# A change to a kernel

A Trainium2 kernel in raw Bass. Each change is traced through the code before it is run; then its result is given, and at the end why.

## The inputs

From the reference program:

~~~python
kernel_name = 'mk_xattn_ffn_d1_seqx_r2_69ca5d'
~~~

The reference program's inputs, by name, type and shape:

~~~text
x: float32 [1, 4096, 512]
ctx_768: float32 [1, 3202, 384]
mask_BxS_bf1: bool [1, 4096]
mask_BxS2_bf1: bool [1, 3202]
L0_xattn_Wq: float32 [512, 128]
L0_xattn_Wk: float32 [384, 128]
L0_xattn_Wv: float32 [384, 512]
L0_xattn_W_film_in: float32 [512, 1024]
L0_xattn_b_film_in: float32 [1024]
L0_xattn_W_film_out: float32 [512, 1024]
L0_xattn_b_film_out: float32 [1024]
L0_xattn_g_norm_in: float32 [512]
L0_xattn_b_norm_in: float32 [512]
L0_xattn_g_norm_out: float32 [512]
L0_xattn_b_norm_out: float32 [512]
L0_xattn_g_ffn: float32 [512]
L0_xattn_b_ffn: float32 [512]
L0_xattn_W1: float32 [512, 2048]
L0_xattn_b1: float32 [2048]
L0_xattn_W2: float32 [2048, 512]
L0_xattn_b2: float32 [512]
L0_xattn_log_dt: float32 [512]
L0_xattn_A_re: float32 [512, 64]
L0_xattn_A_im: float32 [512, 64]
L0_xattn_C_re: float32 [512, 64]
L0_xattn_C_im: float32 [512, 64]
L0_xattn_D_skip: float32 [512]
L0_xattn_mod_gate: float32 []
L0_ffn_w1: float32 [2048, 512]
L0_ffn_conv_w: float32 [2048, 1, 3]
L0_ffn_conv_b: float32 [2048]
L0_ffn_w2: float32 [512, 2048]
~~~

## The kernel

This version passes the check below. Parts that the changes do not touch are left out, as marked.

~~~python
import math
from contextlib import ExitStack
import numpy as np
import concourse.bass as bass
from concourse import mybir
F32 = mybir.dt.float32
BF16 = mybir.dt.bfloat16
F32R = mybir.dt.float32r
I32 = mybir.dt.int32
U8 = mybir.dt.uint8
ALU = mybir.AluOpType
ACT = mybir.ActivationFunctionType
AX = mybir.AxisListType
P = 128
T, D = 4096, 512
G, DV = 3202, 384
# ... lines 17 to 21 left out
TILES = T // P
# ... lines 23 to 25 left out
VC = DV // P
# ... lines 27 to 35 left out
BANK = 512
SCORE_CHUNKS = -(-G // BANK)
ROUND = 1.5 * 2 ** 23
def phase_scope(nc):
    scope = ExitStack()
    def sb(name, shape, dt=F32):
        return scope.enter_context(nc.sbuf_tensor(name, shape, dt))
    def ps(name, shape, dt=F32):
        return scope.enter_context(nc.psum_tensor(name, shape, dt))
# ... lines 45 to 48 left out
def after(m, b):
    return (m + 1, 0) if b else (m, 1)
def key_rows(h):
    at = h % 2 * 2 * DH
    return slice(at, at + DH), slice(at + DH, at + 2 * DH), slice(h * DH, (h + 1) * DH)
def prepare(nc, sem, const, a, KT, mean, dram, wide_rows):
    scope, sb, ps = phase_scope(nc)
# ... lines 56 to 65 left out
    with scope:
# ... lines 67 to 77 left out
        film = sb("film_prep", [P, VC, BANK])
        gate = sb("gate_prep", [P, 1])
        fb = sb("fb_prep", [P, 2, 8])
# ... lines 81 to 95 left out
        W = sb("W_prep", [P, LEVELS + 1, 2, PAIRS])
# ... lines 97 to 115 left out
        with nc.Block() as block:
            @block.sync
            def _(sp):
# ... lines 119 to 132 left out
                def load_ring(q):
                    if q >= 2:
                        sp.wait_ge(s["mp_done"], uses_to(q - 2))
                    if q in FILMS:
                        side, half = divmod(q // 2, 2)
# ... lines 138 to 144 left out
                def store_product(q):
                    sp.wait_ge(s["mp_read"], uses_to(q))
                    if q in FILMS:
                        side, half = divmod(q // 2, 2)
                        sp.dma_start(dram["wf_" + SIDES[side]][:, :, half * D:(half + 1) * D], film[:]).then_inc(s["film_stored"], 16)
                    else:
                        k = q // 2
                        sp.dma_start(dram["b1"][k * BANK:(k + 1) * BANK].unsqueeze(0), row[:, k % 2]).then_inc(s[f"row_stored{k % 2}"], 16)
                for j, name in enumerate(("A_re", "A_im", "C_re", "C_im")):
                    sp.dma_start(sc[:, j], a[name + "_pairs"]).then_inc(s["small_in"], 16)
                for e in range(2):
                    sp.dma_start(sc[NS * e:NS * (e + 1), 4], a["log_dt_pairs"][e, :].partition_broadcast(NS)).then_inc(s["small_in"], 16)
# ... lines 157 to 159 left out
                sp.dma_start(gate[:], a["mod_gate"].partition_broadcast(P)).then_inc(s["film_rows_in"], 16)
                for k, side in enumerate(SIDES):
                    sp.dma_start(fb[:, k], a["b_film_" + side].rearrange("(p e) -> p e", e=8)).then_inc(s["film_rows_in"], 16)
# ... lines 163 to 182 left out
                sp.wait_ge(s["fb_ready"], 1)
                sp.dma_start(dram["fb"].rearrange("j (p e) -> p j e", e=8), fb[:]).then_inc(s["fb_stored"], 16)
# ... lines 185 to 193 left out
            def _(pool):
# ... lines 195 to 220 left out
                pool.dma_start(dram["W"][:, :, :, :], W[:]).then_inc(s["tables_stored"], 16)
# ... lines 222 to 226 left out
            def _(dve):
# ... lines 228 to 289 left out
                def film_offsets():
# ... lines 291 to 293 left out
                    dve.sem_inc(s["fb_ready"], 1)
# ... lines 295 to 338 left out
                def factors():
# ... lines 340 to 354 left out
                    dve.sem_inc(s["root_wanted"], 1)
# ... lines 356 to 362 left out
                def first_root():
# ... lines 364 to 367 left out
                    dve.sem_inc(s["root_wanted"], 1)
                def second_root():
# ... lines 370 to 378 left out
                    dve.sem_inc(s["tables_ready"], 1)
# ... lines 380 to 415 left out
            def _(act):
# ... lines 417 to 437 left out
                def copy_product(q):
                    if q in FILMS:
                        if q:
                            act.wait_ge(s["film_stored"], 16 * (q // 2))
                        for c in range(VC):
                            u = bank_use(q, c)
                            act.wait_ge(s["mp_done"], u + 1)
                            nc.scalar.activation(film[:, c, :], mp[u % 2][:], ACT.Copy, scale=gate[:, 0:1]).then_inc(s["mp_read"], 1)
# ... lines 446 to 589 left out
    at = TABLE + VC * 2 * D
    return wide[:, at:at + D], wide[:, at + D:at + 2 * D]
def attention(nc, sem, block, const, a, KT, dram, wide, passed_on):
    scope, sb, ps = phase_scope(nc)
    ident, ones = const["ident"], const["ones"]
    with scope:
        ctx = sb("ctx", [P, GC, DV])
        hidden = wide[:, 2 * G:2 * G + -(-G // 4)].bitcast(I8)[:, 0:G]
        S = sb("S", [P, 2, H, G])
# ... lines 599 to 646 left out
        def _(sp):
# ... lines 648 to 654 left out
            sp.dma_start(mask8, a["mask2"].partition_broadcast(P)).then_inc(s["mask_in"], 16)
# ... lines 656 to 664 left out
            sp.wait_ge(s["e_used"], H * TILES + 2)
            film_in, (gain, offset) = film_in_of(wide), norm_in_of(wide)
            sp.dma_start(film_in, dram["wf_in"][:, :, :]).then_inc(passed_on["film_in"], 16)
            sp.dma_start(gain, a["g_norm_in"].partition_broadcast(P)).then_inc(passed_on["norm_in"], 16)
            sp.dma_start(offset, a["b_norm_in"].partition_broadcast(P)).then_inc(passed_on["norm_in"], 16)
        @block.gpsimd
        def _(pool):
# ... lines 672 to 676 left out
            def turn(n, b, last=False):
# ... lines 678 to 691 left out
                for j in range(SCORE_CHUNKS):
                    nc.gpsimd.tensor_tensor(S[:, b, 0, chunk(j)], S[:, b, 0, chunk(j)], S[:, b, 3, chunk(j)],
                                            ALU.add).then_inc(s["summed"], 1)
# ... lines 695 to 700 left out
        def _(dve):
# ... lines 702 to 711 left out
            def segments(n, b, h):
                dve.wait_ge(s["score_copied"], GROUPS * n + SCORE_CHUNKS * (pair_of(h) + 1) + 2)
                dve.sem_inc(s["passed"], 1)
# ... lines 715 to 752 left out
            def check(n, b):
                dve.wait_ge(s["flags_copied"], n + 1)
                dve.sem_inc(s["passed"], 1)
# ... lines 756 to 761 left out
                dve.sem_inc(s["tops_final"], 1)
# ... lines 763 to 776 left out
            dve.sem_inc(s["e_used"], 2)
# ... lines 778 to 791 left out
            dve.wait_ge(s["summed01"], SCORE_CHUNKS * TILES)
            for j in range(SCORE_CHUNKS):
                nc.vector.tensor_tensor(S[:, 1, 0, chunk(j)], S[:, 1, 0, chunk(j)], S[:, 1, 2, chunk(j)], ALU.add).then_inc(s["last_summed"], 1)
        @block.scalar
        def _(act):
            act.sem_inc(s["score_copied"], 2)
            act.sem_inc(s["turn_copied"], 2)
            act.sem_inc(s["u_stored"], 16)
            act.sem_inc(s["u_copied"], 1)
            def copy_scores(n, b, p, j):
                act.wait_ge(s["score_done"], GROUPS * n + SCORE_CHUNKS * p + j + 1)
# ... lines 803 to 828 left out
            def copy_turned(n, b, g):
                act.wait_ge(s["turned"], TURNS * n + g + 1)
# ... lines 831 to 838 left out
            def copy_context(n):
                act.wait_ge(s["times_done"], TURNS * (n + 1) + 2)
                act.sem_inc(s["passed"], 1)
                act.wait_ge(s["u_stored"], 16 * (n + 1))
                act.sem_inc(s["passed"], 1)
                nc.scalar.activation(u[:], up[:, 0:DV], ACT.Copy, scale=tmask[:, bass.ds(n, 1)]).then_inc(s["u_copied"], 1)
                act.wait_ge(s["u_copied"], n + 2)
                act.sem_inc(s["passed"], 1)
                act.dma_start(dram["u"][bass.ts(n, P), :], u[:]).then_inc(s["u_stored"], 16)
# ... lines 848 to 905 left out
            with act.Fori(0, STEADY // UNROLL) as i:
                for j in range(UNROLL):
                    turn(UNROLL * i + FIRST + j, (FIRST + j) % 2)
            for n in range(TILES - 1, TILES + 3):
                turn(n, n % 2)
        @block.tensor
        def _(pe):
            pe.sem_inc(s["times_done"], 2)
            def scores(n, b, p, j):
                if p == 0 and j == 0:
                    pe.wait_ge(s[f"q_in{b}"], 16 * 4 * ((n - b) // 2 + 1) if isinstance(n, int) else 16 * 2 * (n - b) + 16 * 4)
                if not isinstance(n, int) or n >= 2:
                    if p == 0:
                        pe.wait_ge(s["summed01"], SCORE_CHUNKS * (n - 2) + j + 1)
                        pe.wait_ge(s["summed02"], SCORE_CHUNKS * (n - 2) + j + 1)
                    else:
                        pe.wait_ge(s["summed"], SCORE_CHUNKS * (n - 2) + j + 1)
                pe.wait_ge(s["score_copied"], GROUPS * n + SCORE_CHUNKS * p + j + 1)
                w = chunk(j).stop - chunk(j).start
                for part in range(2):
                    for e, h in enumerate((1, 2) if p == 0 else (0, 3)):
                        at = slice(h % 2 * 2 * DH, (h % 2 + 1) * 2 * DH)
# ... lines 928 to 936 left out
            def turn_attention(n, b, g):
                if isinstance(n, int) and n == TILES - 1:
                    pe.wait_ge(s["last_summed"], g + 1)
                else:
                    pe.wait_ge(s["summed"], TURNS * n + g + 1)
# ... lines 942 to 946 left out
                last.then_inc(s["turned"], 1)
# ... lines 948 to 1007 left out
            with pe.Fori(0, STEADY // UNROLL) as i:
                for j in range(UNROLL):
                    turn(UNROLL * i + FIRST + j, (FIRST + j) % 2)
            for n in range(TILES - 1, TILES + 2):
                turn(n, n % 2)
    return s
def modulate(nc, sem, block, attended, const, a, W, root_table, powers, first_tables, X, dram, wide, passed_on):
    scope, sb, ps = phase_scope(nc)
    GP = PART // 2
    PIECE = 16
# ... lines 1018 to 1038 stand in the diff
        wg = early[:, 0:VC * D].rearrange("p (c n) -> p c n", c=VC)
        wb = early[:, VC * D:2 * VC * D].rearrange("p (c n) -> p c n", c=VC)
        fbg = early[:, 2 * VC * D:2 * VC * D + 2 * D]
        by_power = M.rearrange("p a b k w -> p (a b) (k w)").rearrange("p (a b) n -> p a b n", a=2)
        tp = [ps(f"mod_tp{k}", [P, VC, P]) for k in range(2)]
        fp = [ps(f"mod_film{k}", [P, 2, BANK]) for k in range(2)]
        x_by_channel = X[:].rearrange("p c d -> p (c d)").rearrange("p (d c) -> p d c", c=TILES)
        s = {n: sem("mod_" + n) for n in (
            "fb_in", "tables_in", "xin0", "xin1", "uin0", "uin1", "x_read", "u_turned", "uT_high", "uT_ready", "film_done", "film_read",
            "std_wanted", "std_ready", "signs_made", "fb_scaled", "fb_ready", "w_split")}
        @block.sync
        def _(sp):
            def load(m, b):
                n = 2 * m + b
                if n >= 2:
                    sp.wait_ge(s["u_turned"], n + 1)
                if n >= TILES - 4:
                    sp.wait_ge(attended["u_stored"], 16 * (n + 2))
# ... lines 1057 to 1081 stand in the diff
            pool.drain()
            pool.wait_ge(passed_on["norm_in"], 32)
            pool.wait_ge(s["fb_in"], 16)
            nc.gpsimd.tensor_tensor(fbg[0:2, D:2 * D], fb[:, 0:D], offset[0:2], ALU.mult)
            nc.gpsimd.tensor_tensor(fbg[0:2, 0:D], fb[:, 0:D], gain[0:2], ALU.mult)
            pool.drain()
            nc.gpsimd.tensor_tensor(fbg[0:2, D:2 * D], fbg[0:2, D:2 * D], fb[:, D:2 * D], ALU.add).then_inc(s["fb_scaled"], 1)
            pool.wait_ge(attended["turned"], SCORE_CHUNKS * TILES)
            pool.wait_ge(s["tables_in"], 32)
            g = nc.gpsimd
            once = W[:, LEVELS]
            for left, right, out in ((once, once, powers[:, 0]), (powers[:, 0], once, powers[:, 1]), (powers[:, 0], powers[:, 0], powers[:, 2])):
                for part in range(2):
                    g.tensor_tensor(by_power[:, 0, part], left[:, part], right[:, part], ALU.mult)
                    g.tensor_tensor(by_power[:, 1, part], left[:, part], right[:, 1 - part], ALU.mult)
                pool.drain()
                g.tensor_tensor(out[:, 0], by_power[:, 0, 0], by_power[:, 0, 1], ALU.subtract)
                g.tensor_tensor(out[:, 1], by_power[:, 1, 0], by_power[:, 1, 1], ALU.add)
                pool.drain()
            def step(Q, at, level, first, w, to):
                for part in range(2):
                    g.tensor_tensor(M[:, part, :, :, 0:w], Q[:, :, :, first:first + w],
                                    W[:, level, part, at].unsqueeze(1).unsqueeze(3).broadcast_to([P, 2, GP, w]), ALU.mult)
                pool.drain()
                g.tensor_tensor(Q[:, 0, :, to:to + w], M[:, 0, 0, :, 0:w], M[:, 1, 1, :, 0:w], ALU.subtract)
# ... lines 1107 to 1113 stand in the diff
                    pool.wait_ge(s["fb_ready"], 1)
                g.tensor_copy(Q[:, :, :, 0], root_table[:, :, at])
                pool.drain()
                step(Q, at, LEVELS, 0, 1, P)
                for level in range(LEVELS):
                    n = 1 << level
                    for first in range(0, n, PIECE):
                        step(Q, at, level, first, min(n, PIECE), n + first)
        @block.vector
        def _(dve):
            dve.sem_inc(s["x_read"], 2)
            def stats_of(m, b):
                dve.wait_ge(s[f"xin{b}"], 16 * (m + 1))
                nc.vector.bn_stats(stats[:, b], xt[:, b, :])
                dve.drain()
                nc.vector.bn_aggr(mv[:, b], stats[:, b]).then_inc(s["std_wanted"], 1)
            def low_u(m, b):
                dve.wait_ge(s["uT_high"], 2 * m + b + 1)
                nc.vector.tensor_tensor(uT[:, b, 1], tp[b][:, :, ::-1], uT[:, b, 0].bitcast(F32), ALU.subtract).then_inc(s["uT_ready"], 1)
            def film(m, b):
                n = 2 * m + b
                dve.wait_ge(s["std_ready"], n + 1)
                nc.vector.reciprocal(rstd[:, b:b + 1], rstd[:, b:b + 1])
                dve.wait_ge(s["film_done"], 2 * n + 1)
                nc.vector.scalar_tensor_tensor(part[:, b], xt[:, b], mv[:, b, 0:1], fp[b][:, 0, :], ALU.subtract, ALU.mult).then_inc(s["x_read"], 1)
                dve.drain()
                dve.wait_ge(s["film_done"], 2 * n + 2)
                nc.vector.scalar_tensor_tensor(x_by_channel[:, :, bass.ds(n, 1)], part[:, b].unsqueeze(2), rstd[:, b:b + 1], fp[b][:, 1, :].unsqueeze(2),
                                               ALU.mult, ALU.add).then_inc(s["film_read"], 1)
            every = [P, VC, D]
            dve.wait_ge(passed_on["norm_in"], 32)
            dve.wait_ge(passed_on["film_in"], 16)
            nc.vector.tensor_tensor(wg[:], wf[:, :, 0:D], gain[:].unsqueeze(1).broadcast_to(every), ALU.mult)
            nc.vector.tensor_tensor(wb[:], wf[:, :, 0:D], offset[:].unsqueeze(1).broadcast_to(every), ALU.mult)
            dve.drain()
            nc.vector.tensor_copy(wf_parts[:, 0, :, 0:D], wg[:])
            nc.vector.tensor_tensor(wb[:], wb[:], wf[:, :, D:2 * D], ALU.add)
            dve.drain()
            nc.vector.tensor_tensor(wf_parts[:, 1, :, 0:D], wg[:], wf_parts[:, 0, :, 0:D].bitcast(F32), ALU.subtract).then_inc(s["w_split"], 1)
            nc.vector.tensor_copy(wf_parts[:, 0, :, D:2 * D], wb[:])
            dve.drain()
            nc.vector.tensor_tensor(wf_parts[:, 1, :, D:2 * D], wb[:], wf_parts[:, 0, :, D:2 * D].bitcast(F32), ALU.subtract).then_inc(s["w_split"], 1)
# ... lines 1156 to 1174 stand in the diff
        def _(act):
            def root(m, b):
                act.wait_ge(s["std_wanted"], 2 * m + b + 1)
                nc.scalar.activation(rstd[:, b:b + 1], mv[:, b, 1:2], ACT.Sqrt, bias=eps2[:, 0:1], scale=1.0 + EPS).then_inc(s["std_ready"], 1)
            def high_u(m, b):
                act.wait_ge(s["u_turned"], 2 * m + b + 3)
                nc.scalar.activation(uT[:, b, 0], tp[b][:, :, ::-1], ACT.Copy).then_inc(s["uT_high"], 1)
            high_u(0, 0)
            act.wait_ge(s["signs_made"], 1)
            root(0, 0)
            with act.Fori(0, TILES // 2 - 1) as i:
                for b in range(2):
                    high_u(*after(i, b))
                    root(*after(i, b))
            high_u(TILES // 2 - 1, 1)
            root(TILES // 2 - 1, 1)
        @block.tensor
        def _(pe):
            pe.sem_inc(s["u_turned"], 2)
            pe.sem_inc(s["film_read"], 2)
            def turn_u(m, b):
                pe.wait_ge(s[f"uin{b}"], 16 * (m + 1))
                for c in range(VC):
                    last = nc.tensor.transpose(tp[b][:, c, :], u[:, b, c * P:(c + 1) * P], const["ident"][:])
                last.then_inc(s["u_turned"], 1)
            def film(m, b, first=False):
                n = 2 * m + b
                pe.wait_ge(s["uT_ready"], n + 1)
                pe.wait_ge(s["film_read"], n + 1)
                for half in range(2):
                    at = slice(half * D, (half + 1) * D)
                    if first:
                        pe.wait_ge(s["w_split"], half + 1)
                    for k, (x, w) in enumerate(((0, 0), (0, 1), (1, 0))):
                        for c in range(VC):
                            nc.tensor.matmul(fp[b][:, half, :], lhsT=uT[:, b, x, c, :], rhs=wf_parts[:, w, c, at], start=(k == 0 and c == 0), stop=False)
                    if first:
                        pe.wait_ge(s["fb_ready"], 1)
                    nc.tensor.matmul(fp[b][:, half, :], lhsT=minus_r[:], rhs=fb_parts[:, at], start=False, stop=True).then_inc(s["film_done"], 1)
            turn_u(0, 0)
            turn_u(0, 1)
            film(0, 0, first=True)
            with pe.Fori(0, TILES // 2 - 1) as i:
                for b in range(2):
                    turn_u(i + 1, b)
                    film(*after(i, b))
            film(TILES // 2 - 1, 1)
def film_of(wide):
    return wide[:, 0:VC * 2 * D].rearrange("p (c n) -> p c n", c=VC)
# ... lines 1224 to 1232 left out
LEVELS = 7
PAIRS = D // 2
CHUNKS = TILES
PART = 32
POWERS = 4
KROW = 2 * P
TABLE = 2 * (PART // 2) * (P + 1)
def s4d(nc, sem, const, a, W, root, powers, first_tables, X, dram, wide, passed_on):
    scope, sb, ps = phase_scope(nc)
    GP = PART // 2
    PARTS = D // PART
    RING = 4
    PIECE = 16
    SIDE = P // CHUNKS
    OUT = 4 * SIDE
    LOADS = 4
    AHEAD = 4
    UP = 2 * SIDE
    ROWS = GP // SIDE
    BLOCK = POWERS
# ... lines 1253 to 1259 stand in the diff
        R = M.rearrange("p a b c k w -> p (a b c k w)")
        turn = sb("s4_turn", [P, BLOCK, 2, 2, BOTH])
        hankel = sb("s4_hankel", [P, LOADS, SIDE, P])
        yT = sb("s4_yT", [P, 4, P])
        UT = yT.rearrange("p (h a) n -> p h a n", a=2)
        y = sb("s4_y", [P, CHUNKS, 2 * PART])
        Kz = sb("s4_Kz", [P, 2, ROWS, CHUNKS * SIDE + 2])
        Krow = sb("s4_Krow", [P, KROW])
        skip = sb("s4_skip", [P, PARTS])
# ... lines 1269 to 1275 left out
        s = {n: sem("s4_" + n) for n in (
            "skip_in", "row_set", "Kz_ready", "Q_ready", "turned", "QT_ready", "U_done", "UT_ready", "U_turned", "U_copied", "turn_ready",
            "K_done", "K_row", "K_stored", "h_in0", "h_in1", "h_in2", "h_in3", "h_used", "S_ready", "y_done", "yT_ready", "y_turned",
            "y_copied", "y_stored")}
        YG = PART // OUT
        HG = PART // SIDE
        TG = GP // 2
        UG = GP // UP
        def pairs(g):
            return slice(GP * g, GP * (g + 1))
        def both(G):
            return slice(BOTH * G, BOTH * (G + 1))
        with nc.Block() as block:
            @block.sync
            def _(sp):
# ... lines 1291 to 1297 left out
                def load(g, j):
# ... lines 1299 to 1301 left out
                    first = CHUNKS * (j % SIDE) + SIDE * (j // SIDE)
                    rows = dram["K"][g, first:first + SIDE, :]
                    skewed = bass.AP(tensor=rows.tensor, offset=rows.offset, ap=[[1, P], [KROW, SIDE], [1, P]])
                    sp.dma_start(hankel[:, j % LOADS], skewed).then_inc(s[f"h_in{j % LOADS}"], 16)
                for i in range(PARTS + 2):
                    g = i - 2
                    if g >= 0:
# ... lines 1309 to 1311 left out
                        if g % 2 == 0 and g:
                            sp.wait_ge(s["y_copied"], YG * g)
                            sp.dma_start(y_by_row[:, :, PART * (g - 2):PART * g], y[:]).then_inc(s["y_stored"], 16)
# ... lines 1315 to 1325 left out
                sp.dma_start(y_by_row[:, :, PART * (PARTS - 2):PART * PARTS], y[:]).then_inc(s["y_stored"], 16)
                sp.wait_ge(s["y_stored"], 16 * PARTS // 2)
            @block.gpsimd
            def _(pool):
# ... lines 1330 to 1333 left out
                def kernel_weights(g):
# ... lines 1335 to 1337 left out
                    for part in range(2):
                        for e in range(2):
                            at = slice(NS * e, NS * (e + 1))
# ... lines 1341 to 1345 left out
                def chunk_turn(G):
                    if G:
                        pool.wait_ge(s["S_ready"], 2 * G)
                    for to, source in ((turn[:, 0:1], W[:, LEVELS:]), (turn[:, 1:], powers)):
                        for part in range(2):
                            nc.gpsimd.tensor_copy(to[:, :, part, part], source[:, :, 0, both(G)])
                        nc.gpsimd.tensor_copy(to[:, :, 1, 0], source[:, :, 1, both(G)])
                        last = nc.gpsimd.tensor_scalar(to[:, :, 0, 1], source[:, :, 1, both(G)], -1.0, None, ALU.mult)
# ... lines 1354 to 1362 left out
            def _(dve):
                v = nc.vector
                def table(g):
                    b = g % RING
                    at = pairs(g)
                    def products(level, first, w, slot):
                        for part in range(2):
                            v.tensor_tensor(M[:, slot, part, :, :, 0:w], Q[b][:, :, :, first:first + w],
                                            W[:, level, part, at].unsqueeze(1).unsqueeze(3).broadcast_to([P, 2, GP, w]), ALU.mult)
                    def sums(to, w, slot):
                        v.tensor_tensor(Q[b][:, 0, :, to:to + w], M[:, slot, 0, 0, :, 0:w], M[:, slot, 1, 1, :, 0:w], ALU.subtract)
                        return v.tensor_tensor(Q[b][:, 1, :, to:to + w], M[:, slot, 0, 1, :, 0:w], M[:, slot, 1, 0, :, 0:w], ALU.add)
                    dve.drain()
                    if g >= RING:
                        dve.wait_ge(s["y_done"], YG * (g - RING + 1))
                    v.tensor_copy(Q[b][:, :, :, 0], root[:, :, at])
                    dve.drain()
                    products(LEVELS, 0, 1, 1)
                    products(0, 0, 1, 0)
                    dve.drain()
                    sums(P, 1, 1)
                    sums(1, 1, 0)
                    for level in range(1, LEVELS):
                        n = 1 << level
                        for first in range(0, n, 2 * PIECE):
                            dve.drain()
                            for slot in range(min(2, -(-n // PIECE))):
                                products(level, first + slot * PIECE, min(n, PIECE), slot)
                            dve.drain()
                            for slot in range(min(2, -(-n // PIECE))):
                                last = sums(n + first + slot * PIECE, min(n, PIECE), slot)
                    last.then_inc(s["Q_ready"], 1)
                def carry(first, halves):
                    G = first // 2
                    width = GP * halves
                    at = slice(GP * (first % 2), GP * (first % 2) + width)
                    blocks = S[:, G % 2, :, 0:CHUNKS, at].rearrange("p s (b j) n -> p s b j n", j=BLOCK)
                    def products(to, power, source, count):
                        for part in range(2):
                            v.tensor_tensor(to[:, part], source[:, part].unsqueeze(1).broadcast_to([P, 2, count, width]),
                                            turn[:, power - 1, part, :, at].unsqueeze(2).broadcast_to([P, 2, count, width]), ALU.mult)
# ... lines 1404 to 1407 left out
                    dve.wait_ge(s["U_copied"], UG * (first + halves))
                    dve.wait_ge(s["turn_ready"], G + 1)
                    r = room(0, BLOCKS)
                    for j in range(1, BLOCK):
                        products(r, 1, blocks[:, :, :, j - 1, :], BLOCKS)
# ... lines 1413 to 1418 left out
                    for k in range(1, BLOCKS):
                        v.tensor_tensor(r, blocks[:, :, k - 1, BLOCK - 1, :].unsqueeze(2).broadcast_to([P, 2, 2, width]), turn[:, BLOCK - 1, :, :, at], ALU.mult)
# ... lines 1421 to 1429 left out
                    products(r[0], 1, ends, BLOCKS - 1)
                    products(r[1], 2, ends, BLOCKS - 1)
                    dve.drain()
                    v.tensor_tensor(r[0][:, 0], r[0][:, 0], r[0][:, 1], ALU.add)
                    v.tensor_tensor(r[1][:, 0], r[1][:, 0], r[1][:, 1], ALU.add)
                    dve.drain()
                    add(0)
                    add(1)
                    dve.drain()
                    products(r[0], 3, ends, BLOCKS - 1)
                    dve.drain()
# ... lines 1441 to 1448 stand in the diff
                    table(2 * G + 2)
                    carry(2 * G, 2)
                    table(2 * G + 3)
                carry(PARTS - 2, 1)
                carry(PARTS - 1, 1)
                dve.wait_ge(s["S_ready"], PARTS)
            @block.scalar
            def _(act):
                act.wait_ge(s["row_set"], 2)
# ... lines 1458 to 1460 left out
                def copy_states(g, k):
                    act.wait_ge(s["U_turned"], UG * g + k + 1)
                    first = GP * (g % 2) + UP * k
                    for part in range(2):
                        last = nc.scalar.activation(S[:, g // 2 % 2, part, 1:CHUNKS + 1, first:first + UP].rearrange("p c (q k) -> p q k c", k=SIDE),
# ... lines 1466 to 1468 left out
                def gather(g):
                    for j in range(TG):
                        act.wait_ge(s["turned"], TG * g + j + 1)
# ... lines 1472 to 1485 left out
                def spread(g):
                    for j in range(YG + 1):
# ... lines 1488 to 1492 left out
                        if j:
# ... lines 1494 to 1496 left out
                            first = PART * (g % 2) + OUT * (j - 1)
                            nc.scalar.activation(y[:, :, first:first + OUT], yp[:].rearrange("p d c -> p c d"), ACT.Copy).then_inc(s["y_copied"], 1)
# ... lines 1499 to 1507 left out
            def _(pe):
                def gather(g):
                    b = g % RING
                    pe.wait_ge(s["Q_ready"], g + 1)
                    def turn_tables(j):
                        if TG * g + j >= 2:
                            pe.wait_ge(s["QT_ready"], TG * g + j - 1)
                        for k in range(2):
                            for part in range(2):
                                last = nc.tensor.transpose(tp[j % 2][:, 2 * k + part, :], Q[b][:, part, 2 * j + k, 1:P + 1], const["ident"][:])
                        last.then_inc(s["turned"], 1)
                    def sum_kernel(j):
# ... lines 1520 to 1523 left out
                        for part in range(2):
                            for k in range(2):
                                pair = 2 * j + k
                                at = CHUNKS * (pair % SIDE)
                                last = nc.tensor.matmul(ksp[at:at + CHUNKS, :], lhsT=Kz[:, part].rearrange("p r x -> p (r x)")[:, CHUNKS * pair:CHUNKS * (pair + 1)],
                                                        rhs=Q[b][:, part, pair, 0:P], start=(j < SIDE // 2 and part == 0),
# ... lines 1530 to 1541 left out
                    for j in range(TG):
# ... lines 1543 to 1548 left out
                        for e in range(2):
                            for k in range(2):
                                pair = 2 * j + k
                                at = CHUNKS * (pair % SIDE)
                                last = nc.tensor.matmul(utp[at:at + CHUNKS, pair // SIDE % 2, :, NS * e:NS * (e + 1)],
                                                        lhsT=x_by_channel[:, PART * g + 2 * pair + e, :],
# ... lines 1555 to 1561 left out
                def spread(g):
                    b = g % RING
                    pe.wait_ge(s["S_ready"], g + 1)
                    def products(j):
                        if YG * g + j >= 2:
                            pe.wait_ge(s["yT_ready"], YG * g + j - 1)
                        for q in range(OUT // SIDE):
                            load = j * (OUT // SIDE) + q
                            channels = [OUT * j + 2 * SIDE * (k // 2) + 2 * q + k % 2 for k in range(SIDE)]
                            pe.wait_ge(s[f"h_in{load % LOADS}"], 16 * (HG // LOADS * g + load // LOADS + 1))
                            for k, d in enumerate(channels):
                                last = nc.tensor.matmul(ytp[j % 2][CHUNKS * k:CHUNKS * (k + 1), q, :], lhsT=x_by_channel[:, PART * g + d, :],
                                                        rhs=hankel[:, load % LOADS, k, :], start=True, stop=False)
                            last.then_inc(s["h_used"], 1)
                            for part in range(2):
                                for k, d in enumerate(channels):
                                    at = slice(NS * (d % 2), NS * (d % 2 + 1))
                                    last = nc.tensor.matmul(ytp[j % 2][CHUNKS * k:CHUNKS * (k + 1), q, :],
                                                            lhsT=S[at, g // 2 % 2, part, 0:CHUNKS, GP * (g % 2) + d // 2],
                                                            rhs=Q[b][at, part, d // 2, 0:P], start=False, stop=(part == 1))
                        last.then_inc(s["y_done"], 1)
# ... lines 1583 to 1616 left out
def feed_forward(nc, sem, const, a, mean, dram, both, passed_on):
    scope, sb, ps = phase_scope(nc)
# ... lines 1619 to 1623 left out
    with scope:
# ... lines 1625 to 1633 left out
        fb = both["lead"][:, 0:2 * D]
# ... lines 1635 to 1689 left out
        with nc.Block() as block:
            @block.sync
            def _(sp):
# ... lines 1693 to 1741 left out
                def load_lead():
# ... lines 1743 to 1748 left out
                    sp.dma_start(early_step, dram["rowstep"][0:BIT_STEP + 2].partition_broadcast(P)).then_inc(s["lead_in"], 16)
# ... lines 1750 to 1753 left out
                sp.dma_start(fb[:], dram["fb"][0, :].partition_broadcast(P)).then_inc(s["fb_in"], 16)
# ... lines 1755 to 1763 left out
                for n in rows:
                    sp.dma_start(rows[n][:], a[n].partition_broadcast(P)).then_inc(s["rows_in"], 16)
# ... lines 1766 to 1809 left out
            def _(pool):
# ... lines 1811 to 1814 left out
                pool.wait_ge(s["fb_in"], 16)
# ... lines 1816 to 1853 left out
                for k in range(QUAD):
                    nc.gpsimd.tensor_tensor(xt[:, 0, k], xt[:, 0, k], fb[:, D:2 * D], ALU.add).then_inc(s["shifted"], 1)
                pool.wait_ge(s["rows_in"], 16 * 3)
                bias(0)
                for g in range(QUADS + 1):
                    if g:
                        back(g - 1)
                    if g == QUADS - 1:
                        pool.wait_ge(s["lead_in"], 32)
                        pool.wait_ge(s["u_turned"], QUAD * QUADS)
                        nc.gpsimd.tensor_tensor(early_rows, early_q, early_step.unsqueeze(1).broadcast_to([P, DC, BIT_STEP + 2]), ALU.mult).then_inc(s["early_rows"], 1)
# ... lines 1865 to 1869 left out
            def _(dve):
                def low_u(g, k):
                    dve.wait_ge(s["uT_high"], QUAD * g + k + 1)
                    nc.vector.tensor_tensor(uT[1], fl[0][:, 0:DV].rearrange("p (c t) -> p c t", t=P), uT[0].bitcast(F32),
                                            ALU.subtract).then_inc(s["uT_low"], 1)
# ... lines 1875 to 1952 left out
                def quantise_x(g):
# ... lines 1954 to 1958 left out
                    dve.sem_inc(s["xt_free"], 1)
# ... lines 1960 to 2016 left out
                def first_low_u(k):
                    dve.wait_ge(s["uT_high"], k + 1)
                    to = first_uT[k % 2]
# ... lines 2020 to 2055 left out
                dve.wait_ge(s["fb_in"], 16)
# ... lines 2057 to 2138 left out
            def _(act):
# ... lines 2140 to 2142 left out
                def store_edges():
# ... lines 2144 to 2146 left out
                    for end in (0, T + 1):
                        act.dma_start(dram["rowstep"][end:end + 1].unsqueeze(0), edge[:]).then_inc(s["rowstep_stored"], 16)
# ... lines 2149 to 2178 left out
                def turn(g):
                    for f in range(FC):
                        F = FC * g + f
# ... lines 2182 to 2273 left out
            def _(pe):
# ... lines 2275 to 2284 left out
                def film(g, k):
                    n = QUAD * g + k
                    pe.wait_ge(s["uT_low"], n + 1)
                    if k == 0 and g:
                        pe.wait_ge(s["hT_low"], n)
                    for half in range(2):
                        terms = [(x_part, w_part, c) for x_part, w_part in TERMS for c in range(VC)]
                        for j, (x_part, w_part, c) in enumerate(terms):
                            last = nc.tensor.matmul(fl[half][:], lhsT=uT[x_part][:, c, :], rhs=wf[w_part][:, c, half * D:(half + 1) * D],
                                                    start=(j == 0), stop=(j == len(terms) - 1))
                    last.then_inc(s["film_done"], 1)
# ... lines 2296 to 2318 left out
                def first(F):
# ... lines 2320 to 2371 left out
                def turn(g):
                    for f in range(FC):
                        F = FC * g + f
# ... lines 2375 to 2459 left out
def bit_feed_forward(nc, sem, const, a, mean, dram, out, both, passed_on):
    scope, sb, ps = phase_scope(nc)
# ... lines 2462 to 2467 left out
    DEEP = 4
# ... lines 2469 to 2472 left out
    with scope:
# ... lines 2474 to 2517 left out
        with nc.Block() as block:
            @block.sync
            def _(sp):
                def load(n):
# ... lines 2522 to 2527 left out
                    sp.dma_start(rowstep[:, 0:w], dram["rowstep"][STEP * n:STEP * n + w].partition_broadcast(P)).then_inc(s["q_in"], 16)
# ... lines 2529 to 2607 left out
            def _(dve):
# ... lines 2609 to 2614 left out
                def add_taps(i):
# ... lines 2616 to 2618 left out
                    for k in range(1, 3):
                        dve.drain()
                        for e in range(2):
                            f = 2 * j + e
                            to = conv[:, j % DEEP, e, 0:w]
# ... lines 2624 to 2760 left out
            def _(pe):
                pe.wait_ge(s["set"], 1)
                def first(i):
# ... lines 2764 to 2792 left out
                def second(i):
                    n, part_of = divmod(i, JC)
                    k, half = divmod(part_of, 2)
# ... lines 2796 to 2801 left out
                    if half == 0 and QUAD * n + k >= 2:
                        pe.wait_ge(s["y_ready"], QUAD * n + k - 1)
                    for f in range(JC * half, JC * (half + 1)):
                        last = nc.tensor.matmul(out_at[n][k][0:r, :], lhsT=gq[:, n % 2, f, r * k:r * (k + 1)], rhs=W2q[:, f, :], start=(f == 0), stop=(f == FC - 1))
                    if half:
# ... lines 2807 to 2820 left out
                for i in range(JC * (BLOCKS - 2) + SECOND_AT):
                    if 2 <= i < ALL:
                        first(i)
# ... lines 2824 to 2838 left out
def xattn_ffn(nc, a, out):
    whole = ExitStack()
    with whole:
        held = []
        def sem(name):
            held.append(nc.alloc_semaphore(name=name))
# ... lines 2845 to 2849 left out
        def sb(name, shape, dt=F32):
            return whole.enter_context(nc.sbuf_tensor(name, shape, dt))
        dram = {
            "xt": nc.dram_tensor("scratch_xt", (T, D), F32).ap(),
            "qt": nc.dram_tensor("scratch_qt", (2, P, T), F32).ap(),
            "u": nc.dram_tensor("scratch_u", (T, DV), F32).ap(),
            "x2": nc.dram_tensor("scratch_x2", (T, D), F32).ap(),
            "qT": nc.dram_tensor("scratch_qT", (P, DC, T + 2 * MARGIN), BF16).ap(),
            "wf_in": nc.dram_tensor("scratch_wf_in", (P, VC, 2 * D), F32).ap(),
            "wf_out": nc.dram_tensor("scratch_wf_out", (P, VC, 2 * D), F32).ap(),
            "fb": nc.dram_tensor("scratch_fb", (2, 2 * D), F32).ap(),
            "W": nc.dram_tensor("scratch_W", (P, LEVELS + 1, 2, PAIRS), F32).ap(),
            "root": nc.dram_tensor("scratch_root", (P, 2, PAIRS), F32).ap(),
            "b1": nc.dram_tensor("scratch_b1", (HID,), F32).ap(),
            "K": nc.dram_tensor("scratch_K", (D // PART, P, KROW), F32).ap(),
            "rowstep": nc.dram_tensor("scratch_rowstep", (T + 2,), F32).ap(),
            "y": nc.dram_tensor("scratch_y", (T, D), F32).ap(),
            "w1l": nc.dram_tensor("scratch_w1l", (HID // P, P, D), F32).ap(),
            "w2l": nc.dram_tensor("scratch_w2l", (HID // P, P, D), F32).ap(),
            "w1q": nc.dram_tensor("scratch_w1q", (P, DC, HID), BF16).ap(),
            "w2q": nc.dram_tensor("scratch_w2q", (P, HID // P, D), BF16).ap(),
# ... lines 2871 to 2889 left out
        passed_on = {n: nc.alloc_semaphore(name="both_" + n) for n in ("film_in", "norm_in", "wf_in", "u_in", "last_q_stored")}
        keys = ExitStack()
        KT = keys.enter_context(nc.sbuf_tensor("KT", [P, H // 2, G], F32R))
        prepare(nc, sem, const, a, KT, mean, dram, wide)
        end_phase()
        rows = ExitStack()
        layer = ExitStack()
        with nc.Block() as block:
            attended = attention(nc, sem, block, const, a, KT, dram, wide, passed_on)
            keys.close()
            X = rows.enter_context(nc.sbuf_tensor("X", [P, TILES, D], F32))
            layer.enter_context(nc.sbuf_tensor("end_of_ctx", [P, 8], F32))
            W = layer.enter_context(nc.sbuf_tensor("W", [P, LEVELS + 1, 2, PAIRS], F32))
            root = layer.enter_context(nc.sbuf_tensor("root", [P, 2, PAIRS], F32))
            powers = layer.enter_context(nc.sbuf_tensor("powers", [P, POWERS - 1, 2, PAIRS], F32))
# ... lines 2905 to 2910 stand in the diff
        end_phase()
        layer.close()
        rows.close()
        both = {"wide": wide, "lead": sb("both_lead", [P, 3 * D]), "W1": sb("both_W1", [P, DC, HID], F32R), "parts": sb("both_parts", [P, 2 * DC * (BIT_STEP + 2)], F32R),
                "taps": sb("both_taps", [P, HID // P, 3]), "tap_bias": sb("both_tap_bias", [P, HID // P]),
                "hidden": whole.enter_context(nc.psum_tensor("both_hidden", [P, 2, BANK], F32)),
                "acc": whole.enter_context(nc.psum_tensor("both_acc", [P, QUAD, BANK], F32))}
        feed_forward(nc, sem, const, a, mean, dram, both, passed_on)
        end_phase()
        bit_feed_forward(nc, sem, const, a, mean, dram, out, both, passed_on)
def kernel(**inputs):
# ... lines 2922 to 2927 left out
    def turned(v):
# ... lines 2929 to 2931 left out
    def rows_turned(v):
        return v.reshape(TILES, P, D)[:, ::-1].reshape(T, D)
    layouts = {"x": [("x", lambda v: v.reshape(T, D)), ("x_turned", rows_turned)], "ctx_768": [("ctx", None), ("ctx_t", turned)], "mask_BxS_bf1": [("mask1_rows", lambda v: v.reshape(TILES, P).T)], "mask_BxS2_bf1": [("mask2", None)],
               "L0_ffn_w1": [("ffn_w1_t", turned)], "L0_ffn_w2": [("ffn_w2_t", turned)], "L0_xattn_Wv": [("Wv_t", turned)],
# ... lines 2936 to 2958 left out
~~~

## The check

Each version is built for the chip and then run in the instruction-level simulator with its race detector on. The run must end, and the outputs must be finite and agree with the reference within bounds. A version can fail by a data race, a semaphore race, a deadlock, NaN or inf, wrong values, a read of memory that it has not written, or a refusal by the build. The simulator fills memory that was never written with NaN and refuses most reads of bytes that still belong to an earlier tile.

## Change 1, to the kernel above

~~~diff
--- before.py
+++ after.py
@@ -1018,21 +1018,21 @@
     with scope:
         u = sb("mod_u", [P, 2, DV])
         xt = sb("mod_xt", [P, 2, D])
-        minus = sb("mod_minus", [P, P])
-        minus_r = sb("mod_minus_r", [P, P], F32R)
+        M = sb("mod_M", [P, 2, 2, GP, PIECE])
+        fb = M.rearrange("p a b k w -> p (a b k w)")[0:2]
+        wf_parts = sb("mod_wf_parts", [P, 2, VC, 2 * D], F32R)
+        own_M = sb("mod_own_M", [P, 2, 2, GP, PIECE])
+        fb_high = own_M.rearrange("p a b k w -> p (a b k w)")[0:2].bitcast(F32R)
+        fb_parts = sb("mod_fb_parts", [P, 2 * D], F32R)
         eps2 = sb("mod_eps2", [P, 1])
         is_low = sb("mod_is_low", [2, 1])
         stats = sb("mod_stats", [P, 2, 6])
         mv = sb("mod_mv", [P, 2, 2])
         rstd = sb("mod_rstd", [P, 2])
+        minus = sb("mod_minus", [P, P])
         uT = sb("mod_uT", [P, 2, 2, VC, P], F32R)
-        M = sb("mod_M", [P, 2, 2, GP, PIECE])
-        sb("mod_gap", [P, 1088])
-        wf_parts = sb("mod_wf_parts", [P, 2, VC, 2 * D], F32R)
-        fb_high = sb("mod_fb_high", [2, 2 * D], F32R)
-        fb_parts = sb("mod_fb_parts", [P, 2 * D], F32R)
+        minus_r = sb("mod_minus_r", [P, P], F32R)
         part = sb("mod_part", [P, 2, D])
-        fb = part.rearrange("p b d -> p (b d)")[0:2]
         wf = film_in_of(wide)
         gain, offset = norm_in_of(wide)
         early = first_tables[2].rearrange("p a k t -> p (a k t)")
@@ -1057,25 +1057,24 @@
                 sp.dma_start(u[:, b], dram["u"][n * P:(n + 1) * P, :]).then_inc(s[f"uin{b}"], 16)
                 sp.wait_ge(s["x_read"], n + 1)
                 sp.dma_start(xt[:, b], a["x_turned"][n * P:(n + 1) * P, :]).then_inc(s[f"xin{b}"], 16)
-            sp.wait_ge(attended["summed"], SCORE_CHUNKS * (TILES - 1))
+            sp.wait_ge(attended["last_summed"], SCORE_CHUNKS)
+            sp.dma_start(fb, dram["fb"][1, :].partition_broadcast(2)).then_inc(s["fb_in"], 16)
+            sp.wait_ge(attended["turned"], SCORE_CHUNKS * TILES)
             sp.wait_ge(attended["u_stored"], 16 * (TILES - 3))
             load(0, 0)
             load(0, 1)
-            sp.wait_ge(attended["last_summed"], SCORE_CHUNKS)
-            sp.dma_start(fb[:], dram["fb"][1, :].partition_broadcast(2)).then_inc(s["fb_in"], 16)
-            sp.wait_ge(attended["turned"], SCORE_CHUNKS * TILES)
             sp.dma_start(W[:], dram["W"][:, :, :, :]).then_inc(s["tables_in"], 16)
             sp.dma_start(root_table[:], dram["root"][:, :, :]).then_inc(s["tables_in"], 16)
             for n in range(2, TILES):
                 load(n // 2, n % 2)
         @block.gpsimd
         def _(pool):
+            pool.wait_ge(attended["last_summed"], SCORE_CHUNKS)
             nc.gpsimd.memset(eps2[:], EPS * EPS)
             nc.gpsimd.memset(minus[:], 0.0)
             nc.gpsimd.memset(is_low[:], 1.0)
             nc.gpsimd.memset(fbg[:], 0.0)
             pool.drain()
-            pool.wait_ge(attended["last_summed"], SCORE_CHUNKS)
             nc.gpsimd.memset(minus[0:2], -1.0)
             nc.gpsimd.tensor_copy(fb_parts[:], fbg[:])
             nc.gpsimd.memset(is_low[0:1], 0.0).then_inc(s["signs_made"], 1)
@@ -1107,7 +1106,7 @@
                 last = g.tensor_tensor(Q[:, 1, :, to:to + w], M[:, 0, 1, :, 0:w], M[:, 1, 0, :, 0:w], ALU.add)
                 pool.drain()
                 return last
-            for t, Q in enumerate(first_tables):
+            for t, Q in enumerate(first_tables[:3]):
                 at = slice(GP * t, GP * (t + 1))
                 if t == 1:
                     pool.wait_ge(s["w_split"], 2)
@@ -1156,19 +1155,40 @@
             dve.wait_ge(s["signs_made"], 1)
             nc.vector.tensor_copy(minus_r[:], minus[:])
             dve.wait_ge(s["fb_scaled"], 1)
-            nc.vector.tensor_copy(fb_high[:], fbg[0:2])
+            nc.vector.tensor_copy(fb_high, fbg[0:2])
             dve.drain()
-            nc.vector.scalar_tensor_tensor(fb_parts[0:2], fb_high[:].bitcast(F32), is_low[:, 0:1], fbg[0:2], ALU.mult, ALU.subtract).then_inc(s["fb_ready"], 1)
+            nc.vector.scalar_tensor_tensor(fb_parts[0:2], fb_high.bitcast(F32), is_low[:, 0:1], fbg[0:2], ALU.mult, ALU.subtract).then_inc(s["fb_ready"], 1)
             low_u(0, 0)
             stats_of(0, 0)
-            with dve.Fori(0, TILES // 2 - 1) as i:
-                for b in range(2):
-                    low_u(*after(i, b))
-                    stats_of(*after(i, b))
-                    film(i, b)
-            low_u(TILES // 2 - 1, 1)
-            stats_of(TILES // 2 - 1, 1)
-            film(TILES // 2 - 1, 0)
+            own = first_tables[3]
+            at = slice(GP * 3, GP * 4)
+            STEPS = [(LEVELS, 0, 1, P)] + [(level, first, min(1 << level, PIECE), (1 << level) + first)
+                                           for level in range(LEVELS) for first in range(0, 1 << level, PIECE)]
+            def products(k):
+                level, first, w, to = STEPS[k]
+                for half in range(2):
+                    nc.vector.tensor_tensor(own_M[:, half, :, :, 0:w], own[:, :, :, first:first + w],
+                                            W[:, level, half, at].unsqueeze(1).unsqueeze(3).broadcast_to([P, 2, GP, w]), ALU.mult)
+            def sums(k):
+                level, first, w, to = STEPS[k]
+                nc.vector.tensor_tensor(own[:, 0, :, to:to + w], own_M[:, 0, 0, :, 0:w], own_M[:, 1, 1, :, 0:w], ALU.subtract)
+                nc.vector.tensor_tensor(own[:, 1, :, to:to + w], own_M[:, 0, 1, :, 0:w], own_M[:, 1, 0, :, 0:w], ALU.add)
+            dve.wait_ge(attended["u_stored"], 16 * (TILES + 1))
+            for n in range(TILES - 1):
+                m, b = divmod(n, 2)
+                low_u(*after(m, b))
+                stats_of(*after(m, b))
+                film(m, b)
+                if n == 0:
+                    dve.wait_ge(s["tables_in"], 32)
+                    nc.vector.tensor_copy(own[:, :, :, 0], root_table[:, :, at])
+                k, half = divmod(n - 1, 2)
+                if 0 <= n - 1 < 2 * len(STEPS):
+                    dve.drain()
+                    if half == 0:
+                        products(k)
+                    else:
+                        sums(k)
             film(TILES // 2 - 1, 1)
             dve.drain()
         @block.scalar
@@ -1253,7 +1273,7 @@
     BLOCKS = CHUNKS // BLOCK
     BOTH = 2 * GP
     with scope:
-        Q = first_tables + [sb("s4_Q3", [P, 2, GP, P + 1])]
+        Q = first_tables
         S = sb("s4_S", [P, 2, 2, CHUNKS + 1, BOTH])
         QT = sb("s4_QT", [P, 2, 4, P])
         M = sb("s4_M", [P, 2, 2, 2, GP, PIECE])
@@ -1441,8 +1461,7 @@
                     v.tensor_tensor(r[0][:, 0], r[0][:, 0], r[0][:, 1], ALU.add)
                     dve.drain()
                     add(2).then_inc(s["S_ready"], halves)
-                dve.sem_inc(s["Q_ready"], 3)
-                table(3)
+                dve.sem_inc(s["Q_ready"], 4)
                 carry(0, 1)
                 carry(1, 1)
                 for G in range(1, PARTS // 2 - 1):
@@ -2905,6 +2924,7 @@
             first_tables = [wide[:, TABLE * g:TABLE * (g + 1)].rearrange("p (a k t) -> p a k t", a=2, t=P + 1) for g in range(2)]
             third_table = layer.enter_context(nc.sbuf_tensor("third_table", [P, 2, PART // 2, P + 1], F32))
             first_tables.append(third_table)
+            first_tables.append(layer.enter_context(nc.sbuf_tensor("fourth_table", [P, 2, PART // 2, P + 1], F32)))
             modulate(nc, sem, block, attended, const, a, W, root, powers, first_tables, X, dram, wide, passed_on)
         end_phase()
         s4d(nc, sem, const, a, W, root, powers, first_tables, X, dram, wide, passed_on)
~~~

### Trace

1. Inventory.
   - The modulate scope is reordered. `fb` moves from `part` onto `M`, and `fb_high` onto new `own_M`. `mod_gap` goes; `minus`, `uT` and `minus_r` move late.
   - SP: the wait on `summed` goes. The `fb` load follows `last_summed`, and the first loads follow `turned`.
   - Pool: its `last_summed` wait comes first, and it builds tables 0 to 2 only.
   - DVE: the Fori becomes 31 unrolled trips that also build table 3, behind a wait on `u_stored`.
   - s4d: `Q = first_tables`, `sem_inc(Q_ready, 4)`, and `table(3)` removed.
   - Layer: `fourth_table` is added.

2. Address map, relative to KT's start. KT is 25616 bytes, 25632 padded; ctx is 26·384·4 = 39936 and ends at 65568. S spans 65568 to 168032, with 12808 bytes per head. X plus `end_of_ctx` also ends at 65568. W ends at 81952, root 84000, powers 90144, third table 106656, fourth 123168. Then u ends at 126240, xt 130336, M 134432, wf_parts 159008, own_M 163104, fb_parts 167200. The five small tensors end at 167392, minus 167904, uT 174048, minus_r 174560, part 178656.

3. Do u and xt hit live scores? Relative to S they cover 57600 to 64768. S[:,1,0] covers 51232 to 64040 and is tile 31's sum, which PE still transposes. SP now waits `attended["turned"]` for `SCORE_CHUNKS * TILES` = 224 before `load(0, 0)`. Those transposes are then complete, so the loads are ordered.

4. Does the early `fb` load hit something? M covers S-relative 64768 to 68864, inside S[:,1,1] (64040 to 76848). Its last reader is the add counted by `summed01`. DVE waits for 224 of those before the `last_summed` adds, and SP waits for 7 `last_summed`. Closed.

5. wf_parts now covers 68864 to 93440 and enters S[:,1,3] at 89656; the old one ended at 88640. Is head 3 of tile 31 read later? The last-tile pool lines are left out. PE turns that tile on `last_summed` alone, and the printed DVE adds wait on `summed01` before touching S[:,1,0]. Head 3 therefore has to be in the sum, or in head 2, by then. DVE writes wf_parts after those adds and a drain. The ordering follows from the printed wait, given that the earlier sum was complete.

6. fb_parts, eps2, is_low and minus lie in S[:,1,3]. Pool writes them only after its moved `last_summed` wait. ACT reaches eps2 after `signs_made`. DVE writes stats and mv after its own adds.

7. fourth_table covers 41088 to 57600 of S: head 3 of buffer 0 and the start of S[:,1,0]. Its first write is `tensor_copy(own[:, :, :, 0], root_table...)` after `tables_in` 32. SP issues those loads after the `turned` wait, so the old readers are finished.

8. uT passes S's end, and minus_r and part lie wholly beyond it, over attention buffers whose lines are left out. High_u writes uT after `u_turned` 3, hence after the modulate transpose; matmuls complete in program order, so PE's attention reads are done. ACT's own attention reads are earlier, and the `u_turned` wait covers them through what PE had waited for. Part is first written by film, after `u_stored` ≥ 16·33: the initial 16 plus 32 stores, so the last store has finished. Minus_r is written earlier, after `norm_in` (all e used) and `signs_made`. Whether something live sits 6016 bytes past S cannot be read here. The same holds for the last u store against uT.

9. M aliasing on pool. The last `fb` reader is the add carrying `fb_scaled`; the first M writer is by_power, after waits on `turned` and `tables_in`, with no drain. Could partitions 0 and 1 be overwritten before they are read? Both instructions serve those partitions from Q7 core 0, and the Trainium skill's GPSIMD page has a core start the next instruction after finishing its share. Read before write is kept. Fb_high is written and read on DVE before products(0), with drains between.

10. Table 3 by hand. STEPS has 1 + 5 + 2 + 4 = 12 entries, needing 24 half-steps.
    - n=0 copies column 0 from root. n=1 drains and runs products(0): W[7], column 0. n=2 drains and writes column 128.
    - n=3 and 4 do level 0, column 1. n=13 and 14 do k=6, level 5 first 0, writing columns 32 to 47.
    - n=23 and 24 do k=11: columns 48 to 63 into 112 to 127.
    
    All 129 columns are written. `at` = 48:64 is group 3, as `pairs(3)` gives. Each half starts after `dve.drain()`, so sums read landed products. The two halves of products write disjoint own_M blocks.

11. Unrolled indices. n=0 gives low_u(0,1), stats(0,1), film(0,0); n=15, m=7, b=1, gives low_u(8,0), film(7,1); n=30 gives low_u(15,1), film(15,0). Film(15,1) follows. Each runs 32 times and matches the ACT and PE counts. The inner name `half` does not shadow buffer `part`.

12. Deadlock? The `fb` load needs only DVE's attention tail. Load(0,0) and load(0,1) find x_read at 2, and the tables are issued next. DVE's tables wait at n=0 therefore depends on no later DVE work. U_stored 528 comes from ACT stores issued before its modulate code. Pool's fb_ready wait at t=1 is met before DVE's loop. No cycle.

13. s4d: table 3 is complete at the phase end, with a final drain, and pool made 0 to 2. Q_ready starts at 4, and the first DVE table is 2·1+2 = 4, so the count reaches 5. The gather waits of g+1 fit. Both table loops compute the same products.

14. Space. Modulate peaks at 178656. The s4d tensors printed sum to 54912 over 123168, giving 178080, and it had that extent before. The wide size and constants are left out, so no exact total can be formed; a sum from the printed offsets, 33024 for wide, gives 211680 against about 212,800, with constants still to add. Tight, and not shown to overflow.

15. Operands. `fb` and `fb_high` are two-partition views of 1024 floats, equal to 2D. The broadcast W operand has the form pool used. All DVE inputs start at partition 0. Legal.

16. Weighing. The riskiest access is minus_r and uT beyond S; uT is closed by PE order, part by the `u_stored` wait, minus_r only by the unseen layout. Next comes the space margin. No printed line gives a fault, and the waits match the new addresses closely. The forecast is a pass, with a data race as the main alternative.

Verdict before the run: it passes the check (chance of passing: 66 in 100).

### Result

The version failed with a data race.

~~~text
RaceCondition: Single-core race (core 0)
WRITE(mod_M) without proper synchronization with prior op READ(mod_M) which is Pool instruction #735, but this WRITE is only synchronized with Pool instructions through #734.
Prior Instruction I-7046 :  PL TensorTensor out=[dt.float32@third_table_set+3584:[[4128, 2], [1, 512]]] in=[dt.float32@third_table_set+3584:[[4128, 2], [1, 512]], dt.float32@mod_M_set+512:[[1024, 2], [1, 512]]] op=AluOpType.add  update:S[mod_fb_scaled]++1
Current Instruction I-7050 :  PL TensorTensor out=[dt.float32@mod_M_set+512:[[1024, 128], [1, 256]]] in=[dt.float32@W_set+3584:[[4096, 128], [1, 256]], dt.float32@W_set+3840:[[4096, 128], [1, 256]]] op=AluOpType.mult 
~~~

## Trying a fix

The prior instruction I-7046 is Pool #735, the add that carries `fb_scaled`. It reads `mod_M` from 512 on partitions 0 and 1, which is `fb[:, D:2 * D]`, since change 1 placed `fb` on `M`. The current I-7050 multiplies W at 3584 by W at 3840 and writes `mod_M` 512 to 767: `by_power[:, 1, 0]` in the first product pass. It is synchronized only through #734. The two waits between them, on `turned` and `tables_in`, do not count the add's completion. The first product writes 0 to 255, whose `fb` readers were drained. Step 9 saw the missing drain and relied on one Q7 core's order instead, which the check does not accept. A repair must complete the add before any product; a drain behind it does that and keeps the alias. The printed `fb_high` to `own_M` reuse on DVE is already drained.

~~~diff
--- before.py
+++ after.py
@@ -1086,4 +1086,5 @@
             pool.drain()
             nc.gpsimd.tensor_tensor(fbg[0:2, D:2 * D], fbg[0:2, D:2 * D], fb[:, D:2 * D], ALU.add).then_inc(s["fb_scaled"], 1)
+            pool.drain()
             pool.wait_ge(attended["turned"], SCORE_CHUNKS * TILES)
             pool.wait_ge(s["tables_in"], 32)
~~~

The drain finishes the add before Pool goes on to `by_power`, so every read of `fb` precedes the products' writes. It changes no semaphore count, address or space total, and it waits only for earlier Pool work, so it adds no deadlock. The remaining risk is a second race that this one hid: `uT` and `minus_r` past the end of S, or `wf_parts` over head 3, where attention lines are left out. The printed waits speak for a pass. Chance of passing: 85 in 100.

The patched version passed the check.

The run confirms that the drain closes the reported pair and that no second fault shows under the check; the patched version was not run on a chip. "A repair must complete the add before any product" is too wide: the first product shares no byte with the add's operand, so the second is the first that needs it. The patch removes the reported race, keeps the whole change and gives up only the overlap of the add with Pool's later work. A Pool wait for `fb_scaled` at 1 before the products would serve too.

## Why change 1 failed

The rule, taken from the message, is that Pool issue order alone does not order a write after a read. Before the change `fb` was a view of `part`, which shares no bytes with `M`. On a chip both instructions start at partition 0, so core 0 serves partitions 0 and 1 in each, and the Trainium skill's GPSIMD page has a core finish its share first. By that page only the checker objects, and for this pair the drain is needed by the check alone.

The trace in hindsight. Step 9 held the fault and closed it with "Read before write is kept". That argument fits the chip, but it assumed that the race detector accepts one Q7 core's order; for this pair the detector demands completion. The step also stopped at "the first M writer is by_power" without offsets, so it never named the product that overlaps the last operand.

The printed code gave the hint. Pool places `pool.drain()` between products into `M` and the sums that read it, and again after the sums, before `M` is rewritten. Step 16 then ranked `minus_r`, `uT` and space as the risks and left step 9 out. Its sentence "No printed line gives a fault" was false under the check, since the undrained add and the `by_power` products are both printed. Its fallback of a data race named the right kind of failure but not this pair. The patched version keeps that layout, so those worries are not faults under the check.

To carry over. When a scratch operand is moved onto a buffer that the same Pool queue rewrites, list its last reader and the first writer that overlaps it by offset, and require a drain or a semaphore wait between them for the checker, even where one Q7 core serves both.
